# A change to a kernel

A Trainium2 kernel in Tile for eight cores. Each change is traced through the code before it is run; then its result is given, and at the end why.

## The inputs

From the reference program:

~~~python
kernel_name = 'mk_conv_preact_d2_conv_nchw384_d61436'
def setup_float32(seed: int = 0):
    np.random.seed(seed)
    _w = jnp.asarray
    def _rec_inputs():
        import jax
        import jax.numpy as jnp
        _gk = jax.random.key(0)
        x = -0.0003483 + 1 * jax.random.normal(jax.random.fold_in(_gk, 1), (1, 384, 192, 192), jnp.float32)
        return x
    x = _rec_inputs()
    def _L0_conv_setup():
        import jax, jax.numpy as jnp
        import numpy as np
        from jax import lax
        DIM = 384
        HEADS = 8
        DS = 2
        def _topk_softmax(attn, kk):
            idx = lax.top_k(attn, kk)[1]
            mask = jax.nn.one_hot(idx, attn.shape[-1], dtype=attn.dtype).sum(-2)
            return jax.nn.softmax(jnp.where(mask > 0, attn, -jnp.inf), axis=-1)
        key = jax.random.key(0)
        ks = jax.random.split(key, 6)
        d = DIM
        x = jax.random.normal(ks[0], (1, d, 192, 192), jnp.float32)
        w_qkv = jax.random.normal(ks[1], (3 * d, d), jnp.float32) * 0.02
        b_qkv = jnp.zeros((3 * d,), jnp.float32)
        w_dw = jax.random.normal(ks[2], (3 * d, 1, 3, 3), jnp.float32) * 0.1
        b_dw = jnp.zeros((3 * d,), jnp.float32)
        w_proj = jax.random.normal(ks[3], (d, d), jnp.float32) * 0.02
        b_proj = jnp.zeros((d,), jnp.float32)
        temperature = jnp.ones((HEADS, 1, 1), jnp.float32)
        a1 = jnp.array([0.2], jnp.float32)
        a2 = jnp.array([0.2], jnp.float32)
        a3 = jnp.array([0.2], jnp.float32)
        a4 = jnp.array([0.2], jnp.float32)
        return {'x': x, 'w_qkv': w_qkv, 'b_qkv': b_qkv, 'w_dw': w_dw, 'b_dw': b_dw, 'w_proj': w_proj, 'b_proj': b_proj, 'temperature': temperature, 'a1': a1, 'a2': a2, 'a3': a3, 'a4': a4}
    _L0_conv_all = _L0_conv_setup()
    _L0_conv_in = {k: v for k, v in _L0_conv_all.items() if k in ('w_qkv', 'b_qkv', 'w_dw', 'b_dw', 'w_proj', 'b_proj', 'temperature', 'a1', 'a2', 'a3', 'a4', )}
    del _L0_conv_all
    def _L1_conv_setup():
        import jax, jax.numpy as jnp
        import numpy as np
        STRIDE = 1
        PAD = 3
        def _dwconv(x, w, stride, pad):
            C = x.shape[1]
            return jax.lax.conv_general_dilated(x, w, window_strides=(stride, stride), padding=[(pad, pad), (pad, pad)], dimension_numbers=('NCHW', 'OIHW', 'NCHW'), feature_group_count=C)
        key = jax.random.key(0)
        k1, k2 = jax.random.split(key)
        x = jax.random.normal(k1, (16, 384, 64, 64), dtype=jnp.float32)
        k_sz = 7
        fan_out = 1 * k_sz * k_sz
        std = np.sqrt(2.0 / fan_out).astype(np.float32)
        weight = jax.random.normal(k2, (384, 1, k_sz, k_sz), dtype=jnp.float32) * std
        return {'x': x, 'weight': weight}
    _L1_conv_all = _L1_conv_setup()
    _L1_conv_in = {k: v for k, v in _L1_conv_all.items() if k in ('weight', )}
    del _L1_conv_all
    return {
        "x": x,
        "L0_conv_w_qkv": _L0_conv_in["w_qkv"],
        "L0_conv_b_qkv": _L0_conv_in["b_qkv"],
        "L0_conv_w_dw": _L0_conv_in["w_dw"],
        "L0_conv_b_dw": _L0_conv_in["b_dw"],
        "L0_conv_w_proj": _L0_conv_in["w_proj"],
        "L0_conv_b_proj": _L0_conv_in["b_proj"],
        "L0_conv_temperature": _L0_conv_in["temperature"],
        "L0_conv_a1": _L0_conv_in["a1"],
        "L0_conv_a2": _L0_conv_in["a2"],
        "L0_conv_a3": _L0_conv_in["a3"],
        "L0_conv_a4": _L0_conv_in["a4"],
        "L1_conv_weight": _L1_conv_in["weight"],
    }
def setup_inputs():
    return {k: jnp.asarray(v).astype(jnp.bfloat16) for k, v in setup_float32(0).items()}
~~~

## The kernel

This version passes the check below. Parts that the changes do not touch are left out, as marked.

~~~python
import numpy as np
import ml_dtypes
import concourse.bass as bass
from concourse import mybir
from concourse.libnrt import ArmIdentity, get_dma_mask_from_physical
from concourse.kernels.custom_comms.mesh import tile_mesh_allgather_device, tile_mesh_alltoall_device
BF = mybir.dt.bfloat16
F32 = mybir.dt.float32
ALU = mybir.AluOpType
ACTF = mybir.ActivationFunctionType
AX = mybir.AxisListType
GROUPS = [list(range(8))]
NPX = 12 * 192 * 192
KS = (24, 32, 36, 38)
SEGS = ((0, 1, 2), (2, 3, 4, 5), (5, 6, 7))
BLKS = ((0, 1, 2), (1, 2, 3, 4), (3, 4, 5))
SOFF = (0, 3, 7)
BOFF = (0, 192, 448)
def input_shard_spec():
    return {}
class Pack:
    def __init__(self):
        self.parts, self.n = {}, 0
    def add(self, name, a):
        a = np.asarray(a, np.float64)
        p, shape = a.shape[0], a.shape[1:]
        w = int(np.prod(shape))
        self.parts[name] = (p, shape, self.n, a.reshape(p, w))
        self.n += w
    def array(self, dt):
        out = np.zeros((128, self.n))
        for p, _, o, a in self.parts.values():
            out[:p, o:o + a.shape[1]] = a
        return np.ascontiguousarray(out).astype(dt)
    def view(self, tile, name):
        p, shape, o, a = self.parts[name]
        v = tile[0:p, o:o + a.shape[1]]
        if len(shape) == 2:
            v = v.rearrange("p (a b) -> p a b", a=shape[0])
        return v
def kernel(tc, ins, outs):
    nc = tc.nc
    pid = nc.partition_id()
    x = ins["x"][:, :, :, :].rearrange("o c h w -> (o c) h w")
    xk = x.rearrange("(k p) h w -> p k h w", p=128)
# ... lines 46 to 51 left out
    for k in range(4):
        for o_, i_ in zip(idx.ravel(), np.rot90(idx, k).ravel()):
            perm[i_, o_] += 0.25
    segm = np.zeros((128, 10)); oh48 = np.zeros((128, 3, 48)); same = np.zeros((128, 7, 128)); hsel = np.zeros((8, 3, 128))
    pairs = [(a, t) for t in range(3) for a in range(3) if set(SEGS[a]) & set(SEGS[t])]
# ... lines 57 to 65 left out
    CA = Pack()
    CA.add("eye", np.eye(128)); CA.add("ind", ind)
    CB = Pack()
    CB.add("perm", perm); CB.add("same", same); CB.add("oh48", oh48); CB.add("eye64", np.tile(np.eye(64), (2, 1)))
    CE = Pack()
    CE.add("ind", ind)
    CF = Pack()
    CF.add("segm", segm);
    CF.add("fold", np.tile(np.eye(64), (2, 1))); CF.add("hmask", hmask); CF.add("eye", np.eye(32));
# ... lines 75 to 82 left out
    AW = 207 * 7
    Ad = nc.dram_tensor("Ad", [2, 54, AW], BF)
    CC = 2
    NCH = 27
    NS = 6
    Od = nc.dram_tensor("Od", [54, 192, 192], BF)
    const = tc.sbuf_pool(name="const", bufs=1)
    cp = const.__enter__()
    s1c = tc.sbuf_pool(name="s1", bufs=1)
    s1 = s1c.__enter__()
    ET = mybir.EngineType
    msc = tc.manual_schedule(engines={ET.PE, ET.DVE, ET.Activation, ET.Pool, ET.SP})
    msc.__enter__()
    ca = cp.tile([128, CA.n], BF, name="ca")
    cb = cp.tile([128, CB.n], BF, name="cb")
    cf = cp.tile([128, CF.n], F32, name="cf")
    ce = s1.tile([128, CE.n], F32, name="ce", tag="pool")
    xs_ = cp.tile([128, 3, 24, 192], BF, name="xs_", tag="xs")
    wqkv_n = s1.tile([128, 9, 384], BF, name="wqkv_n", tag="qT")
    wp_n = s1.tile([128, 3, 384], BF, name="wp_n", tag="gda")
    hsel_f = s1.tile([8, 384], F32, name="hsel_f", tag="sgb")
    hsel_t = hsel_f[:].rearrange("h (t p) -> h t p", t=3)
    w7 = cp.tile([54, 49], BF, name="w7")
    edg = cp.tile([128, 2], F32, name="edg")
    b_q = cp.tile([128, 9], BF, name="b_q")
    b_d = cp.tile([128, 18], BF, name="b_d")
    dw = cp.tile([128, 9, 9], BF, name="dw")
    b_pj = cp.tile([128, 384], BF, name="b_pj")
    bp3 = cp.tile([128, 3], BF, name="bp3")
    b4 = cp.tile([128, 3], F32, name="b4")
    sx = cp.tile([128, 2, 3], F32, name="sx")
    bsq = cp.tile([128, 3], F32, name="bsq")
    bsh = cp.tile([128, 3, 2], BF, name="bsh")
    ey97 = cp.tile([97, 96], BF, name="ey97")
    tmp8 = cp.tile([8, 1], BF, name="tmp8")
    a_b = cp.tile([128, 4], BF, name="a_b")
    wq = ins["L0_conv_w_qkv"][:, :].rearrange("(t p) c -> p t c", p=128)
    with nc.allow_non_contiguous_dma(reason="small"):
        nc.scalar.dma_start(out=ca[:], in_=t_ca[:, :])
        for k in range(3):
            for h0, h1 in ((0, 12), (12, 24)) if k < 2 else ((0, 12), (12, 20), (20, 24)):
                nc.sync.dma_start(out=xs_[:, k, h0:h1], in_=xk[:, k, bass.ds(pid * 24 + h0, h1 - h0), :])
        nc.sync.dma_start(out=ce[:], in_=t_ce[:, :])
        nc.sync.dma_start(out=b_pj[0:32, :], in_=t_it[:, :])
        w7d = ins["L1_conv_weight"][:, :, :, :].rearrange("c a i j -> c (a i j)")
        for i in range(3):
            nc.sync.dma_start(out=wqkv_n[:, 3 * i:3 * i + 3], in_=wq[:, 3 * i:3 * i + 3])
        nc.sync.dma_start(out=w7[0:48], in_=w7d[bass.ds(pid * 48, 48), :])
        nc.sync.dma_start(out=w7[48:54], in_=w7d[bass.ds(pid * 6, 6), :])
    def late_loads():
        with nc.allow_non_contiguous_dma(reason="small"):
            yield nc.sync.dma_start(out=b_q[:], in_=ins["L0_conv_b_qkv"][:].rearrange("(t p) -> p t", p=128))
            yield nc.sync.dma_start(out=cb[:], in_=t_cb[:, :])
            yield nc.sync.dma_start(out=dw[:], in_=ins["L0_conv_w_dw"][:, :, :, :].rearrange("(t p) a i j -> p t (a i j)", p=128))
            yield nc.sync.dma_start(out=bp3[:], in_=ins["L0_conv_b_proj"][:].rearrange("(t p) -> p t", p=128))
            yield nc.sync.dma_start(out=edg[:], in_=t_edge[:, :][bass.ds(pid, 1), :].broadcast_to([128, 2]))
            yield nc.sync.dma_start(out=wp_n[:], in_=ins["L0_conv_w_proj"][:, :].rearrange("(t p) c -> p t c", p=128))
            for j in range(2):
                yield nc.sync.dma_start(out=b_d[64 * j:64 * j + 64], in_=ins["L0_conv_b_dw"][:].rearrange("(t p) -> p t", p=64))
            yield nc.sync.dma_start(out=tmp8[:], in_=ins["L0_conv_temperature"][:, :, :].rearrange("h a b -> h (a b)"))
            yield nc.sync.dma_start(out=hsel_f[:], in_=t_hs[:, :])
            yield nc.sync.dma_start(out=cf[:], in_=t_cf[:, :])
            yield nc.sync.dma_start(out=b_pj[0:96, :], in_=ins["L0_conv_b_proj"][:].rearrange("(o c) -> o c", o=1).broadcast_to([96, 384]))
            for i in range(4):
                yield nc.sync.dma_start(out=a_b[:, i:i + 1], in_=ins[f"L0_conv_a{i+1}"][:].rearrange("(o a) -> o a", o=1).broadcast_to([128, 1]))
    ey, indb = (CA.view(ca, n) for n in ("eye", "ind"))
    perm_t, ey64, same_t, oh_t = (CB.view(cb, n) for n in ("perm", "eye64", "same", "oh48"))
    ind32 = CE.view(ce, "ind")
    itt = b_pj[0:32, :]
    indTt = itt.rearrange("g (k p) -> g k p", k=3)
    segm_t, hm, ey32, fold_t = (CF.view(cf, n) for n in ("segm", "hmask", "eye", "fold"))
    ones32 = cp.tile([128, 1], F32, name="ones32")
    onesb = cp.tile([128, 104], BF, name="onesb")
    mhalf = cp.tile([128, 8], F32, name="mhalf")
    gdum = cp.tile([128, 1], F32, name="gdum")
    npxb = cp.tile([128, 1], BF, name="npxb")
    nc.vector.memset(npxb[:], 12.0)
    nc.vector.memset(ones32[:], 1.0)
    nc.vector.memset(onesb[:], 1.0)
    nc.vector.memset(mhalf[:], -0.5)
    psb_c = tc.psum_pool(name="psb", bufs=2)
    psb = psb_c.__enter__()
    psp_c = tc.psum_pool(name="psp", bufs=2)
    psp = psp_c.__enter__()
    def bankA(dt=F32):
        return psp.tile([128, 2, 512] if dt == F32 else [128, 2, 1024], dt, name="pa", tag="pa")
    def bankC():
        return psp.tile([128, 2, 512], F32, name="pa", tag="pa")
    def bankB(dt=F32):
        return psb.tile([128, 2, 512] if dt == F32 else [128, 2, 1024], dt, name="pb", tag="pb")
    dg = cp.tile([128, 81, 64], BF, name="dg")
    hs = s1.tile([128, 8, 3, 96], BF, name="hs", tag="hs")
    hr = s1.tile([128, 8, 3, 96], BF, name="hr", tag="hr")
    nc.vector.memset(hs[:], 0.0)
    Asb = s1.tile([54, 207, 7], BF, name="Asb", tag="xsT")
    nc.vector.memset(Asb[:], 0.0)
    xc = xs_[:].rearrange("p k h w -> p k (h w)")
    ps1 = bankA()
    pst = bankB()
    sq = cp.tile([128, 7, 2], F32, name="sq")
    junk = cp.tile([128, 4608], BF, name="junk", tag="Z")
    pieces = ((0, 0, 1250, 2304), (0, 2304, 3554, 4608), (1, 0, 1250, 2304), (1, 2304, 3554, 4608),
              (2, 0, 1250, 2304), (2, 2304, 3120, 3840), (2, 3840, 4240, 4608))
    def sq_sum(i):
        nc.tensor.matmul(pst[0:32, 0, 2:4], ind32[:, pieces[i][0], :], sq[:, i, :], start=(i == 0), stop=(i == 6))
    for i, (k, lo, mid, hi) in enumerate(pieces):
        for j in range(lo, hi, 128):
            nc.tensor.matmul(ps1[:, 0, 0:32], xc[:, k, j:j + 128], indb[:, k, :], start=(i == 0 and j == 0), stop=(i == 6 and j + 128 == hi))
        nc.scalar.activation(out=junk[:, lo:mid], in_=xc[:, k, lo:mid], func=ACTF.Square, accum_out=sq[:, i, 0:1])
        nc.vector.scalar_tensor_tensor(out=junk[:, mid:hi], in0=xc[:, k, mid:hi], scalar=1.0, in1=xc[:, k, mid:hi],
                                       op0=ALU.mult, op1=ALU.mult, accum_out=sq[:, i, 1:2])
    sm1 = cp.tile([128, 32], F32, name="sm1")
    nc.vector.tensor_copy(out=sm1[:], in_=ps1[:, 0, 0:32])
    for i in range(7):
        sq_sum(i)
    nc.tensor.matmul(pst[0:32, 0, 0:1], sm1[:], ones32[:], start=True, stop=True)
    pw = bankA()
    def warm(n):
        for _ in range(n):
            nc.tensor.matmul(pw[:, 0, :], ey, xc[:, 0, 0:512], start=True, stop=True)
    st1 = cp.tile([32, 2], F32, name="st1")
    nc.vector.tensor_copy(out=st1[:, 0:1], in_=pst[0:32, 0, 0:1])
    nc.vector.tensor_reduce(out=st1[:, 1:2], in_=pst[0:32, 0, 2:4], axis=AX.X, op=ALU.add)
    st1g = cp.tile([32, 8, 2], F32, name="st1g")
    tile_mesh_allgather_device(tc, st1g[:], st1[:], "R p f -> S p R f", replica_groups=GROUPS)
    wT = cp.tile([128, 3, 1152], BF, name="wT")
    for g in range(3):
        pt = bankB(BF) if g < 2 else bankA(BF)
        for t in range(3):
            for k in range(3):
                nc.tensor.transpose(pt[:, k // 2, 384 * (k % 2) + 128 * t:384 * (k % 2) + 128 * t + 128], wqkv_n[:, 3 * g + t, 128 * k:128 * k + 128], ey)
        nc.scalar.copy(out=wT[:, 0:2, 384 * g:384 * g + 384], in_=pt[:, 0, 0:768].rearrange("p (k c) -> p k c", k=2))
        nc.scalar.copy(out=wT[:, 2, 384 * g:384 * g + 384], in_=pt[:, 1, 0:384])
    s1s = cp.tile([32, 2], F32, name="s1s")
    ag1_done = nc.vector.tensor_reduce(out=s1s[:], in_=st1g[:].rearrange("p r f -> p f r"), axis=AX.X, op=ALU.add)
    mr1 = cp.tile([32, 2], F32, name="mr1")
    v1 = cp.tile([32, 2], F32, name="v1")
    nc.vector.scalar_tensor_tensor(out=v1[:, 0:1], in0=s1s[:, 0:1], scalar=-1.0 / NPX / NPX, in1=s1s[:, 0:1], op0=ALU.mult, op1=ALU.mult)
    nc.vector.tensor_scalar(out=v1[:, 1:2], in0=s1s[:, 1:2], scalar1=1.0 / NPX, scalar2=1e-5, op0=ALU.mult, op1=ALU.add)
    nc.vector.tensor_tensor(out=v1[:, 0:1], in0=v1[:, 0:1], in1=v1[:, 1:2], op=ALU.add)
    nc.gpsimd.tensor_tensor(out=mr1[:, 1:2], in0=v1[:, 0:1], in1=mhalf[0:32, 0:1], op=ALU.pow)
    nc.vector.tensor_scalar(out=mr1[:, 0:1], in0=s1s[:, 0:1], scalar1=1.0 / NPX, scalar2=None, op0=ALU.mult)
    pch = bankB()
    mr1h = cp.tile([32, 2, 2], BF, name="mr1h")
    nc.vector.tensor_copy(out=mr1h[:, 0], in_=mr1[:])
    nc.vector.tensor_tensor(out=mr1h[:, 1], in0=mr1[:], in1=mr1h[:, 0], op=ALU.subtract)
    for k in range(3):
        for f in range(2):
            nc.tensor.matmul(pch[:, 0, 2 * k:2 * k + 2], indTt[:, k, :], mr1h[:, f], start=(f == 0), stop=(f == 1))
    warm(1)
    pt = bankB(BF)
    nc.tensor.transpose(pt[0:49, 0, 0:54], w7[:], ey[0:54, 0:54])
    warm(1)
    late = late_loads()
    first_late = next(late)
    tc.add_manual_dep(first_late.ins, ag1_done.ins.name, mybir.DependencyInfo(mybir.DependencyClass.Sync, mybir.DependencyReason.DATA), reason="later loads behind the first exchange")
    for _ in late:
        pass
    chn = cp.tile([128, 3, 2], F32, name="chn")
    nc.vector.tensor_copy(out=chn[:].rearrange("p k f -> p (k f)"), in_=pch[:, 0, 0:6])
    mhl = cp.tile([128, 3, 2], BF, name="mhl")
    bias = cp.tile([128, 9], F32, name="bias")
    def scale_w(a, z):
        for k in range(3):
            nc.vector.tensor_scalar(out=wT[:, k, a:z], in0=wT[:, k, a:z], scalar1=chn[:, k, 1:2], scalar2=None, op0=ALU.mult)
    def mk_bias(a, z):
        pbi = bankB()
        for t in range(a, z):
            for k in range(3):
                nc.tensor.matmul(pbi[:, 0, 2 * t:2 * t + 2], wT[:, k, 128 * t:128 * t + 128], mhl[:, k, :], start=(k == 0), stop=(k == 2))
        nc.vector.tensor_reduce(out=bias[:, a:z], in_=pbi[:, 0, 2 * a:2 * z].rearrange("p (t f) -> p t f", f=2), axis=AX.X, op=ALU.add)
        nc.vector.tensor_tensor(out=bias[:, a:z], in0=b_q[:, a:z], in1=bias[:, a:z], op=ALU.subtract)
# ... lines 255 to 258 left out
    w7T = cp.tile([49, 54], BF, name="w7T")
    nc.vector.tensor_copy(out=w7T[:], in_=pt[0:49, 0, 0:54])
    qkp = s1.tile([128, 6, 14, 98], BF, name="qkp", tag="pool")
    evc = tc.sbuf_pool(name="ev", bufs=2)
    evp = evc.__enter__()
    def pads(tt):
        nc.vector.memset(tt[:, :, :, 0:1], 0.0)
        nc.vector.memset(tt[:, :, :, 97:98], 0.0)
    pads(qkp)
    def exchange(grp, hr, t0=0, nt=3):
        ts = slice(t0, t0 + nt)
        nc.vector.tensor_copy(out=hs[:, bass.ds((pid + 7) % 8, 1), ts, :], in_=grp[:, :, 1, 1:97].unsqueeze(1))
        nc.vector.tensor_copy(out=hs[:, bass.ds((pid + 1) % 8, 1), ts, :], in_=grp[:, :, 12, 1:97].unsqueeze(1))
        tile_mesh_alltoall_device(tc, hr[:, :, ts].rearrange("p r t w -> p r (t w)"), hs[:, :, ts].rearrange("p r t w -> p r (t w)"), replica_groups=GROUPS)
    def halos(grp, hr, t0=0, nt=3):
        ts = slice(t0, t0 + nt)
        nc.vector.tensor_scalar(out=grp[:, :, 0, 1:97].unsqueeze(1), in0=hr[:, bass.ds((pid + 7) % 8, 1), ts, :], scalar1=edg[:, 0:1], scalar2=None, op0=ALU.mult)
        return nc.vector.tensor_scalar(out=grp[:, :, 13, 1:97].unsqueeze(1), in0=hr[:, bass.ds((pid + 1) % 8, 1), ts, :], scalar1=edg[:, 1:2], scalar2=None, op0=ALU.mult)
    def qkv_tile(t, dst, hook=None, grp=None, hrx=None, first=None, bank0=None, mid=None):
        for n, u in enumerate((0, 5, 1, 2, 3, 4)):
            pq = bank0() if bank0 and n == 0 else bankA()
            for k in range(3):
                for i in range(2):
                    rr = 4 * u + 2 * i
                    nc.tensor.matmul(pq[:, i, 0:384], wT[:, k, 128 * t:128 * t + 128], xs_[:, k, rr:rr + 2, :].rearrange("p h w -> p (h w)"),
                                     start=(k == 0), stop=(k == 2))
            if first and n == 0:
                first()
            ev = evp.tile([128, 2, 2, 192], BF, name="ev")
            nc.scalar.activation(out=ev[:].rearrange("p a b w -> p a (b w)"), in_=pq[:, :, 0:384], func=ACTF.Identity, bias=bias[:, t:t + 1])
            vm = evp.tile([128, 2, 192], BF, name="vm", bufs=1)
            nc.vector.tensor_tensor(out=vm[:], in0=ev[:, :, 0, :], in1=ev[:, :, 1, :], op=ALU.max)
            if mid:
                mid()
            nc.vector.tensor_tensor(out=dst[:, 1 + 2 * u:3 + 2 * u, 1:97], in0=vm[:, :, 0::2], in1=vm[:, :, 1::2], op=ALU.max)
            if grp is not None and n == 1:
                exchange(grp, *hrx)
            if hook:
                hook()
            yield
    def run(units):
        for _ in units:
            pass
    def dw_tile(t, src, out, o0, act=(0,), qs=(0, 1)):
        for q in qs:
            ps = bankB()
            for tap in range(9):
                di, dj = tap // 3, tap % 3
                for i in range(2):
                    for j in range(2):
                        r0 = 6 * q + 3 * j + di
                        nc.tensor.matmul(ps[64 * j:64 * j + 64, i, 0:288], dg[64 * i:64 * i + 64, 9 * t + tap, :],
                                         src[64 * i:64 * i + 64, r0:r0 + 3, dj:dj + 96], start=(tap == 0), stop=(tap == 8))
            fs = slice(288 * q, 288 * q + 288)
            for i in range(2):
                b_ = bd32[:, 2 * t + i:2 * t + i + 1]
                if q in act:
                    nc.scalar.activation(out=out[:, o0 + i, fs], in_=ps[:, i, 0:288], func=ACTF.Identity, bias=b_)
                else:
                    nc.vector.tensor_scalar(out=out[:, o0 + i, fs], in0=ps[:, i, 0:288], scalar1=b_, scalar2=None, op0=ALU.add)
    xs2v = s1.tile([128, 3, 12, 192], BF, name="xs2v", tag="qT")
    xs2 = cp.tile([128, 3, 12, 96], BF, name="xs2", tag="Z")
    n0 = [0]
    def first_tile():
        n0[0] += 1
        n = n0[0]
        if n == 1:
            scale_w(128, 1152)
        elif n == 4:
            mk_bias(1, 9)
        elif n in (5, 7, 9):
            k = n // 2 - 2
            nc.vector.tensor_tensor(out=xs2v[:, k], in0=xs_[:, k, 0::2, :], in1=xs_[:, k, 1::2, :], op=ALU.add)
        elif n in (11, 12, 13, 16, 17, 18):
            h, k = (0, n - 11) if n < 14 else (1, n - 16)
            hr_ = slice(6 * h, 6 * h + 6)
            if n == 11:
                nc.vector.tensor_scalar(out=b4[:], in0=bp3[:], scalar1=4.0, scalar2=None, op0=ALU.mult)
            nc.vector.scalar_tensor_tensor(out=xs2[:, k, hr_], in0=xs2v[:, k, hr_, 0::2], scalar=b4[:, k:k + 1], in1=xs2v[:, k, hr_, 1::2],
                                           op0=ALU.add, op1=ALU.add, accum_out=sx[:, h, k:k + 1])
    xsT = s1.tile([96, 8, 12, 48], BF, name="xsT", tag="xsT")
    def mk_xsT(r0):
        pt = bankB(BF)
        for r in range(4):
            for k in range(3):
                c0 = 512 * (r % 2) + 128 * k
                nc.tensor.transpose(pt[0:96, r // 2, c0:c0 + 128], xs2[:, k, r0 + r, :], ey)
        for h in range(2):
            o_ = xsT[:, :, r0 + 2 * h:r0 + 2 * h + 2, :].rearrange("p s r c -> p r s c")
            for r in range(2):
                i_ = pt[0:96, h, 512 * r:512 * r + 384].rearrange("p (s c) -> p s c", s=8)
                if h == 0:
                    nc.scalar.mul(out=o_[:, r], in_=i_, mul=0.5)
                else:
                    nc.vector.tensor_scalar(out=o_[:, r], in0=i_, scalar1=0.5, scalar2=None, op0=ALU.mult)
    n4 = [0]
    bd32 = cp.tile([128, 18], F32, name="bd32")
    tm8 = cp.tile([8, 1], F32, name="tm8")
    tmp_c = cp.tile([128, 3], F32, name="tmp_c")
    wpT = cp.tile([128, 3, 384], BF, name="wpT")
    def later_tile():
        n4[0] += 1
        n = n4[0]
        if n in (3, 5, 8):
            mk_xsT({3: 0, 5: 4, 8: 8}[n])
        if n == 1:
            nc.vector.tensor_copy(out=tm8[:], in_=tmp8[:])
            nc.vector.tensor_copy(out=bd32[:], in_=b_d[:])
            nc.vector.tensor_copy(out=ey97[:], in_=ey[0:97, 0:96])
            nc.vector.memset(ey97[96:97, :], 1.0)
        if n == 14:
            nc.vector.scalar_tensor_tensor(out=bsq[:], in0=b4[:], scalar=-576.0, in1=sx[:, 0], op0=ALU.mult, op1=ALU.add)
            nc.vector.tensor_tensor(out=bsq[:], in0=bsq[:], in1=sx[:, 1], op=ALU.add)
            nc.vector.scalar_tensor_tensor(out=bsq[:], in0=bsq[:], scalar=0.5, in1=b4[:], op0=ALU.mult, op1=ALU.mult)
            nc.vector.tensor_copy(out=bsh[:, :, 0], in_=bsq[:])
            nc.vector.tensor_tensor(out=bsh[:, :, 1], in0=bsq[:], in1=bsh[:, :, 0], op=ALU.subtract)
        if n == 6:
            ptp = bankB()
            for t in range(3):
                nc.tensor.matmul(ptp[:, 0, t:t + 1], hsel_t[:, t, :], tm8[:], start=True, stop=True)
            nc.vector.tensor_copy(out=tmp_c[:], in_=ptp[:, 0, 0:3])
        if n == 10:
            pt = bankB(BF)
            for k in range(3):
                for t in range(3):
                    c0 = 384 * k + 128 * t
                    nc.tensor.transpose(pt[:, c0 // 1024, c0 % 1024:c0 % 1024 + 128], wp_n[:, t, 128 * k:128 * k + 128], ey)
            wpf = wpT[:].rearrange("p k o -> p (k o)")
            nc.vector.tensor_copy(out=wpf[:, 0:1024], in_=pt[:, 0, :])
            nc.vector.tensor_copy(out=wpf[:, 1024:1152], in_=pt[:, 1, 0:128])
        if n == 13:
            halos(qkp[:, 0:3], hr)
    q0 = qkv_tile(0, qkp[:, 0], first_tile)
    for _ in range(3):
        next(q0)
    p7 = bankB()
    nc.tensor.matmul(p7[0:54, 0, 0:49], w7T[:], perm_t, start=True, stop=True)
    for d in range(7):
        nc.vector.tensor_copy(out=Asb[:, 103 + 3 - d, :], in_=p7[0:54, 0, 7 * d:7 * d + 7])
    for b in range(2):
        nc.sync.dma_start(out=Ad[b], in_=Asb[:].rearrange("c u d -> c (u d)"))
    Adh = Ad[:, :, :].tensor
    def toeplitz(T, slot, c):
        src = bass.AP(Adh, c * AW + 103 * 7, [[54 * AW - 52 * 7, 2], [-7, 52], [1, 728]])
        return nc.sync.dma_start(out=T[:, slot].rearrange("p m d -> p (m d)"), in_=src)
    nc.gpsimd.tensor_tensor(out=dg[:], in0=ey64.unsqueeze(1).broadcast_to([128, 81, 64]),
                            in1=dw[:].rearrange("p t f -> p (t f)").unsqueeze(2).broadcast_to([128, 81, 64]), op=ALU.mult)
    xh = x.rearrange("c h w -> h c w")
    xr = cp.tile([104, 48, 2, 200], BF, name="xr")
    nc.gpsimd.memset(xr[:, :, :, 0:4], 0.0)
    nc.gpsimd.memset(xr[:, :, :, 196:200], 0.0)
    nc.gpsimd.memset(xr[0:4, :, 0, 4:196], 0.0)
    nc.gpsimd.memset(xr[96:104, :, 1, 4:196], 0.0)
    T1 = cp.tile([104, 24, 104, 7], BF, name="T1")
    def behind(dma, ins):
        tc.add_manual_dep(dma.ins, ins.ins.name, mybir.DependencyInfo(mybir.DependencyClass.Sync, mybir.DependencyReason.DATA), reason="bulk load behind an exchange")
    for q in range(8):
        cs = slice(6 * q, 6 * q + 6)
        nc.sync.dma_start(out=xr[4:104, cs, 0, 4:196], in_=xh[0:100, bass.ds(pid * 48 + 6 * q, 6), :])
        nc.sync.dma_start(out=xr[0:100, cs, 1, 4:196], in_=xh[92:192, bass.ds(pid * 48 + 6 * q, 6), :])
    for c in range(24):
        toeplitz(T1, c, c)
    run(q0)
    run(qkv_tile(1, qkp[:, 1], first_tile))
    run(qkv_tile(2, qkp[:, 2], first_tile, grp=qkp[:, 0:3], hrx=(hr,)))
    run(qkv_tile(3, qkp[:, 3], later_tile))
    run(qkv_tile(4, qkp[:, 4], later_tile))
    run(qkv_tile(5, qkp[:, 5], later_tile, grp=qkp[:, 3:6], hrx=(hr,)))
    qk_h = cp.tile([128, 12, 576], BF, name="qk_h", tag="Z")
    qkT = s1.tile([96, 6, 2, 768], BF, name="qkT", tag="qT")
    def flip(t):
        for i in range(2):
            pt = bankA(BF)
            for u in range(6):
                nc.tensor.transpose(pt[0:96, 0, 128 * u:128 * u + 128], qk_h[:, 2 * t + i, 96 * u:96 * u + 96], ey)
            o_ = qkT[:, :, :, 128 * t + 64 * i:128 * t + 64 * i + 64]
            i_ = pt[0:96, 0, 0:768].rearrange("p (u j c) -> p u j c", j=2, c=64)
            (nc.vector.tensor_copy if i == 0 else nc.scalar.copy)(out=o_, in_=i_)
    ssq = s1.tile([128, 2, 6], F32, name="ssq")
    jsq = s1.tile([128, 2, 576], BF, name="jsq", tag="gda")
    def squares(t):
        nc.scalar.activation(out=jsq[:, 0], in_=qk_h[:, 2 * t], func=ACTF.Square, accum_out=ssq[:, 0, t:t + 1])
        nc.vector.scalar_tensor_tensor(out=jsq[:, 1], in0=qk_h[:, 2 * t + 1], scalar=1.0, in1=qk_h[:, 2 * t + 1], op0=ALU.mult, op1=ALU.mult,
                                       accum_out=ssq[:, 1, t:t + 1])
    for t in range(6):
        dw_tile(t, qkp[:, t], qk_h, 2 * t)
        if t:
            flip(t - 1)
            if t < 5:
                squares(t - 1)
        if t == 0:
            halos(qkp[:, 3:6], hr)
    vp = s1.tile([128, 3, 14, 98], BF, name="vp", tag="pool")
    pads(vp)
    smg, nu, hold = [], [0], [None]
    gate = {"pow": 6, "norms": 9, "prk": 10, "exp": 17}
    def step(k, n=99):
        for _ in range(k):
            if gate.get(hold[0], 0) > n:
                break
            hold[0] = next(smg[0], None)
    def mid():
        if nu[0] >= 3:
            step(1, nu[0] + 1)
    def hook():
        nu[0] += 1
        n = nu[0]
        if n == 13:
            halos(vp[:, 0:2], hrv, 0, 2)
        if n >= 4:
            step(4, n)
    gv = []
    def last_flip():
        flip(5)
        squares(4)
        squares(5)
    v6 = qkv_tile(6, vp[:, 0], hook, bank0=bankB, mid=mid, first=last_flip)
    next(v6)
    qf = qkT[:].rearrange("p u j c -> p (u j) c")
    psS, psN = bankB(), bankB()
    so = 0
    for t in range(3):
        k0, kn = 384 + 48 * SEGS[t][0], 48 * len(SEGS[t])
        for n in range(12):
            nc.tensor.matmul(psS[:, 0, so:so + kn], qf[:, n, 128 * t:128 * t + 128], qf[:, n, k0:k0 + kn], start=(n == 0), stop=(n == 11))
        so += kn
    for i in range(2):
        nc.tensor.matmul(psN[64 * i:64 * i + 64, 0, 0:6], fold_t, ssq[:, i, :], start=True, stop=True)
    pay = s1.tile([128, 150], F32, name="pay", tag="gda")
    sg = s1.tile([128, 10, 48], F32, name="sg", tag="sgb")
    nc.vector.tensor_tensor(out=sg[:], in0=psS[:, 0, 0:480].rearrange("p (s d) -> p s d", d=48), in1=segm_t.unsqueeze(2).broadcast_to([128, 10, 48]), op=ALU.mult)
    for t in range(3):
        nc.vector.tensor_reduce(out=pay[:, 48 * t:48 * t + 48], in_=sg[:, SOFF[t]:SOFF[t] + len(SEGS[t])].rearrange("p s d -> p d s"), axis=AX.X, op=ALU.add)
    nc.vector.tensor_copy(out=pay[:, 144:150], in_=psN[:, 0, 0:6])
    payg = s1.tile([128, 8, 150], F32, name="payg", tag="hr")
    tile_mesh_allgather_device(tc, payg[:], pay[:], "R p f -> S p R f", replica_groups=GROUPS)
    bdA = s1.tile([128, 640], BF, name="bdA")
    nc.vector.memset(bdA[:], 0.0)
    def softmax():
        def bc(ap, n):
            return ap.unsqueeze(2).broadcast_to([128, 3, n])
        smx = s1.tile([128, 2100], F32, name="smx", tag="qT")
        so_ = [0]
        def small(a, b=None):
            w = a * (b or 1)
            v = smx[:, so_[0]:so_[0] + w]
            so_[0] += w
            return v.rearrange("p (a b) -> p a b", a=a) if b else v
        S = small(150)
        nc.vector.tensor_reduce(out=S[:], in_=payg[:].rearrange("p r f -> p f r"), axis=AX.X, op=ALU.add)
# ... lines 509 to 511 left out
        rn = small(2, 3)
        nc.gpsimd.tensor_tensor(out=rn[:].rearrange("p a j -> p (a j)"), in0=S[:, 144:150], in1=mhalf[:, 0:6], op=ALU.pow)
        yield "pow"
        rh = s1.tile([128, 2, 3], BF, name="rh")
        nc.vector.tensor_copy(out=rh[:, 0], in_=rn[:, 1])
        nc.vector.tensor_tensor(out=rh[:, 1], in0=rn[:, 1], in1=rh[:, 0], op=ALU.subtract)
        dk = s1.tile([128, 2, 3, 48], BF, name="dk")
        nc.vector.tensor_tensor(out=dk[:], in0=oh_t.unsqueeze(1).broadcast_to([128, 2, 3, 48]), in1=rh[:].unsqueeze(3).broadcast_to([128, 2, 3, 48]), op=ALU.mult)
        nc.vector.scalar_tensor_tensor(out=rn[:, 0], in0=rn[:, 0], scalar=-1.0, in1=tmp_c[:], op0=ALU.mult, op1=ALU.mult)
        L0 = small(3, 48)
        nc.vector.tensor_tensor(out=L0[:], in0=S[:, 0:144].rearrange("p (j f) -> p j f", j=3), in1=bc(rn[:, 0], 48), op=ALU.mult)
        yield "norms"
        prk = bankB()
        for t in range(3):
            pl = [(i, a) for i, (a, tt) in enumerate(pairs) if tt == t]
            for n, (i, a) in enumerate(pl):
                for f in range(2):
                    nc.tensor.matmul(prk[:, 0, 48 * t:48 * t + 48], same_t[:, i, :], dk[:, f, a, :], start=(n == 0 and f == 0), stop=(n == len(pl) - 1 and f == 1))
        yield "prk"
        D = small(3, 80)
        N, srt = D[:, :, 0:48], D[:, :, 48:80]
        nc.vector.tensor_tensor(out=N, in0=L0[:], in1=prk[:, 0, 0:144].rearrange("p (j f) -> p j f", j=3), op=ALU.mult)
        yield
        wk = small(3, 48)
        for it in range(4):
            for j in range(3):
                src = N[:, j] if it == 0 else wk[:, j]
                nc.vector.max(out=srt[:, j, 8 * it:8 * it + 8], in_=src)
                yield
                if it < 3:
                    nc.vector.match_replace(out=wk[:, j], in_to_replace=srt[:, j, 8 * it:8 * it + 8], in_values=src, imm_value=-1e30)
                    yield
        mn = small(3, 1)
        nc.vector.tensor_reduce(out=mn[:, :, 0], in_=N, axis=AX.X, op=ALU.min)
        yield
        X = small(3, 80)
        nc.vector.tensor_tensor(out=X[:], in0=D[:], in1=mn[:].broadcast_to([128, 3, 80]), op=ALU.subtract)
        yield
        mk = small(4, 144)
        for i, kk in enumerate(KS):
            th = srt[:, :, 48 - kk:49 - kk].broadcast_to([128, 3, 48])
            nc.vector.tensor_tensor(out=mk[:, i].rearrange("p (j f) -> p j f", j=3), in0=N, in1=th, op=ALU.is_le)
            yield "exp" if i == 3 else None
        nc.scalar.activation(out=X[:], in_=X[:], func=ACTF.Exp, scale=-1.0)
        yield
        Z = small(4, 3)
# ... lines 558 to 560 left out
        for i in (3, 2, 1, 0):
            hi = 48 + 48 - KS[i]
            P_ = small(3)
# ... lines 564 to 569 left out
        yield
        nc.vector.tensor_tensor(out=Z[:], in0=Z[:], in1=a_b[:].unsqueeze(2).broadcast_to([128, 4, 3]), op=ALU.mult)
        yield
        acc = small(3, 48)
        m3 = [mk[:, i].rearrange("p (j f) -> p j f", j=3) for i in range(4)]
        for i in range(4):
            nc.vector.tensor_tensor(out=acc[:] if i == 0 else m3[i], in0=m3[i], in1=bc(Z[:, i], 48), op=ALU.mult)
            yield
            if i:
                nc.vector.tensor_tensor(out=acc[:], in0=acc[:], in1=m3[i], op=ALU.add)
                yield
        nc.vector.tensor_tensor(out=acc[:], in0=acc[:], in1=X[:, :, 0:48], op=ALU.mult)
        yield
        for t in range(3):
            ns = len(SEGS[t])
            o0 = BOFF[t] + 48 * SEGS[t][0] - 64 * BLKS[t][0]
            nc.vector.tensor_tensor(out=bdA[:, o0:o0 + 48 * ns].rearrange("p (s d) -> p s d", d=48), in0=acc[:, t].unsqueeze(1).broadcast_to([128, ns, 48]),
                                    in1=segm_t[:, SOFF[t]:SOFF[t] + ns].unsqueeze(2).broadcast_to([128, ns, 48]), op=ALU.mult)
            yield
    smg.append(softmax())
    hrv = s1.tile([128, 8, 3, 96], BF, name="hrv", tag="hr")
# ... lines 591 to 595 left out
    T2 = cp.tile([104, 24, 104, 7], BF, name="T2", tag="xs")
    for c in range(24):
        toeplitz(T2, c, 24 + c)
    vd = cp.tile([128, 6, 576], BF, name="vd", tag="Z")
# ... lines 600 to 607 left out
    st1r = cp.tile([104, 2, 32], F32, name="st1r")
# ... lines 609 to 612 left out
    AT = s1.tile([128, 10, 128], BF, name="AT", tag="hr")
    bdp = s1.tile([128, 10, 2, 64], BF, name="bdp", tag="hs")
    nc.vector.tensor_copy(out=bdp[:], in_=bdA[:].rearrange("p (b c) -> p b c", c=64).unsqueeze(2).broadcast_to([128, 10, 2, 64]))
    pt = bankA(BF)
# ... lines 617 to 621 left out
    g = s1.tile([128, 3, 2, 576], BF, name="g", tag="pool")
    PT = s1.tile([96, 8, 12, 54], BF, name="PT", tag="qT")
    gsum = s1.tile([128, 3, 2], F32, name="gsum")
# ... lines 625 to 634 left out
    PTr = cp.tile([97, 100, 54], BF, name="PTr", tag="Z")
# ... lines 636 to 638 left out
    st2m = cp.tile([104, 8, 5], F32, name="st2m")
    st2v = cp.tile([104, 8, 5], F32, name="st2v")
    st2mg = cp.tile([104, 8, 5], F32, name="st2mg")
    st2vg = cp.tile([104, 8, 5], F32, name="st2vg")
    def stats(r):
        nc.tensor.matmul(psm[0:104, 0, 0:384], onesb[0:96, :], tP[:, :, r, :], start=(r == 0), stop=(r == 11))
    def totals(out, src, f):
        red = cp.tile([104, 32], F32, name=f"red{f}")
        nc.vector.tensor_reduce(out=red[:], in_=src.rearrange("p (g c) -> p g c", c=12), axis=AX.X, op=ALU.add)
        yield
        nc.vector.scalar_tensor_tensor(out=out[:, :, 0:4], in0=red[:].rearrange("p (s g) -> p s g", g=4), scalar=4.0,
                                       in1=st1r[:, f].rearrange("p (s g) -> p s g", g=4), op0=ALU.mult, op1=ALU.add)
        yield
        nc.vector.tensor_copy(out=out[:, :, 4].rearrange("p (g d) -> p g d", d=2), in_=out[:, 0, 0:4].unsqueeze(2).broadcast_to([104, 4, 2]))
    ccx = tc.collective(replica_groups=GROUPS, shared_outs=[PTr[:], st2mg[:], st2vg[:]], sems=5)
    cc = ccx.__enter__()
    xs_sems, got_p = list(cc.sems), []
    def a2a(out, src):
        sem = xs_sems.pop(0)
        inc = cc.remote_dma_broadcast_einops(out, src, remote_sem=sem, rearrange="R P S F -> S P R F")
        return lambda: cc.wait_inc(sem, inc, acquire=[out])
    with nc.allow_non_contiguous_dma(reason="small"):
        for c0, cn in ((0, 48), (48, 6)):
            nc.sync.dma_start(out=PTr[96:97, 2:98, c0:c0 + cn], in_=ins["L0_conv_b_proj"][:][bass.ds(pid * cn, cn)].rearrange("(a o c) -> a o c", a=1, o=1).broadcast_to([1, 96, cn]))
    for m in range(6):
        r = 2 * m
        two = bankB()
        ps = [two[0:96, 0, 0:384], two[0:96, 1, 0:384] if m < 5 else bankC()[0:96, 0, 0:384]]
# ... lines 667 to 678 left out
        if m == 0:
            gh = s1.tile([128, 3], BF, name="gh")
            gt = s1.tile([128, 3], F32, name="gt")
# ... lines 682 to 703 left out
    mr2 = cp.tile([104, 2, 5], F32, name="mr2")
    nc.vector.tensor_reduce(out=mr2[:, 0], in_=st2mg[:].rearrange("p r f -> p f r"), axis=AX.X, op=ALU.add)
    nc.vector.tensor_scalar(out=mr2[:, 0], in0=mr2[:, 0], scalar1=1.0 / NPX, scalar2=None, op0=ALU.mult)
    nm = cp.tile([104, 2, 5], F32, name="nm")
# ... lines 708 to 716 left out
    msq = cp.tile([104, 5], F32, name="msq")
    s2v = cp.tile([104, 5], F32, name="s2v")
    def second_moment():
        nc.vector.tensor_tensor(out=msq[:], in0=mr2[:, 0], in1=mr2[:, 0], op=ALU.mult)
        nc.vector.tensor_scalar(out=msq[:], in0=msq[:], scalar1=-1.0, scalar2=1e-5, op0=ALU.mult, op1=ALU.add)
        nc.vector.tensor_reduce(out=s2v[:], in_=st2vg[:].rearrange("p r f -> p f r"), axis=AX.X, op=ALU.add)
        nc.vector.scalar_tensor_tensor(out=s2v[:], in0=s2v[:], scalar=1.0 / NPX, in1=msq[:], op0=ALU.mult, op1=ALU.add)
        for cs in (slice(0, 1), slice(1, 5)):
            nc.gpsimd.tensor_tensor(out=mr2[:, 1, cs], in0=s2v[:, cs], in1=mhalf[0:104, cs], op=ALU.pow)
    pd2 = s1.tile([97, 2, 100, 2, CC], BF, name="pd2", tag="hs")
    PDs, pus = {}, {}
    def dup(q):
        c0 = CC * q
        PD = pd2[:, q] if q < 2 else pd.tile([97, 100, 2, CC], BF, name="PD")[:]
        nc.scalar.copy(out=PD, in_=PTr[:, :, c0:c0 + CC].unsqueeze(2).broadcast_to([97, 100, 2, CC]))
        PDs[q] = PD.rearrange("p l d c -> p (l d) c")
    def where(q):
        c0 = CC * q
        if c0 < 48:
            return c0, c0 // 12, (T1, c0) if c0 < 24 else (T2, c0 - 24)
        return c0 - 48, 4, (T1, c0 - 48)
    def spread(q, n=2):
        pu = bankB()
        for i in range(min(n, NCH - q)):
            PDf = PDs.pop(q + i)
            for c in range(CC):
                for b in range(2):
                    o0 = 192 * c + 96 * b
                    nc.tensor.matmul(pu[0:104, i, o0:o0 + 96], PDf[:, 96 * b:96 * b + 104, c], ey97[:], start=True, stop=True)
            pus[q + i] = pu[0:104, i]
    def prep(q):
        x0, gq, _ = where(q)
        pu = pus.pop(q)
        for c in range(CC):
            for b in range(2):
                o0 = 192 * c + 96 * b
                xv = xr[:, x0 + c, b, 4:196].rearrange("p (w d) -> p w d", d=2)
                nc.vector.scalar_tensor_tensor(out=xv, in0=xv, scalar=nm[:, b, gq:gq + 1], op0=ALU.subtract, op1=ALU.add,
                                               in1=pu[:, o0:o0 + 96].unsqueeze(2).broadcast_to([104, 96, 2]))
                yield
# ... lines 757 to 785 left out
    CE_ = CC * 288
    Ls = [lp.tile([128, 7, CE_], BF, name=f"L{i}") for i in range(NS)]
# ... lines 788 to 791 left out
    def arms(engine):
        for arm in tc.SwitchCoreId([engine], n=128):
            r = arm.logical % 8
            peers = [next(a for a in (ArmIdentity(k, n=128) for k in range(128)) if a.logical == arm.logical - r + i) for i in range(8)]
            yield arm, r, peers
    def conv(q):
        x0, gq, (T, t0) = where(q)
        o = s2.tile([104, CC, 2, 192], BF, name="o")
        if q == 0:
            dup(3)
        for c in range(CC):
            pc = psp.tile([128, 512], F32, name="pc")
# ... lines 804 to 806 left out
            tt = s2.tile([104, 2, 192], BF, name="tt")
# ... lines 808 to 822 left out
    dummy = cp.tile([1, 8], F32, name="dummy")
    nc.vector.memset(dummy[:], 0.0)
    with tc.collective(replica_groups=GROUPS, shared_outs=[t[:] for t in Ls], sems=2 * NS) as cc:
        credit = cc.sems[NS:]
        def send(q):
            c0, L, sem = CC * q, Ls[q % NS], cc.sems[q % NS]
            for arm, r, peers in arms(ET.Pool):
                if r:
                    if q >= NS:
                        cc.wait_inc(credit[q % NS], 2, block_collective=True)
                    mask = get_dma_mask_from_physical(int(arm) % 128, int(peers[0]) % 128)
                    src = Od[c0:c0 + CC, :, :].rearrange("c h w -> (c h w)").rearrange("(p f) -> p f", p=128)
# ... lines 835 to 839 left out
        def land(q):
            c0, L = CC * q, Ls[q % NS]
            for arm, r, peers in arms(ET.SP):
                if r == 0:
                    nc.sync.dma_start(out=(ovl[1:8, c0:c0 + CC] if c0 < 48 else ovx[1:8, c0 - 48:c0 - 48 + CC]).rearrange("r c f -> r (c f)").rearrange("r (p f) -> p r f", p=128), in_=L[:])
            if q + NS < NCH:
                for arm, r, peers in arms(ET.Pool):
                    if r == 0:
                        cc.remote_sem_update_broadcast(credit[q % NS], release=[L[:]])
                        cc.wait_inc(credit[q % NS], 2, acquire_for_writing=[dummy[:]])
# ... lines 850 to 862 left out
~~~

## The check

Each version is built for the chip and then run in the instruction-level simulator with its race detector on. The run must end, and the outputs must be finite and agree with the reference within bounds. A version can fail by a data race, a semaphore race, a deadlock, NaN or inf, wrong values, a read of memory that it has not written, or a refusal by the build. The simulator fills memory that was never written with NaN and refuses most reads of bytes that still belong to an earlier tile. Tile gives a tile its slot at its first write; tiles of one tag take their slots in the order in which the code first writes them, while other ready work may be reordered; a deadlock over slots is found when the kernel is built.

## Change 1, to the kernel above

~~~diff
--- before.py
+++ after.py
@@ -170,7 +170,7 @@
         return psp.tile([128, 2, 512], F32, name="pa", tag="pa")
     def bankB(dt=F32):
         return psb.tile([128, 2, 512] if dt == F32 else [128, 2, 1024], dt, name="pb", tag="pb")
-    dg = cp.tile([128, 81, 64], BF, name="dg")
+    dg = cp.tile([128, 72, 64], BF, name="dg")
     hs = s1.tile([128, 8, 3, 96], BF, name="hs", tag="hs")
     hr = s1.tile([128, 8, 3, 96], BF, name="hr", tag="hr")
     nc.vector.memset(hs[:], 0.0)
@@ -307,7 +307,7 @@
                 for i in range(2):
                     for j in range(2):
                         r0 = 6 * q + 3 * j + di
-                        nc.tensor.matmul(ps[64 * j:64 * j + 64, i, 0:288], dg[64 * i:64 * i + 64, 9 * t + tap, :],
+                        nc.tensor.matmul(ps[64 * j:64 * j + 64, i, 0:288], dg[64 * i:64 * i + 64, 9 * t - 9 + tap, :],
                                          src[64 * i:64 * i + 64, r0:r0 + 3, dj:dj + 96], start=(tap == 0), stop=(tap == 8))
             fs = slice(288 * q, 288 * q + 288)
             for i in range(2):
@@ -316,7 +316,11 @@
                     nc.scalar.activation(out=out[:, o0 + i, fs], in_=ps[:, i, 0:288], func=ACTF.Identity, bias=b_)
                 else:
                     nc.vector.tensor_scalar(out=out[:, o0 + i, fs], in0=ps[:, i, 0:288], scalar1=b_, scalar2=None, op0=ALU.add)
-    xs2v = s1.tile([128, 3, 12, 192], BF, name="xs2v", tag="qT")
+    qx = s1.tile([128, 9216], BF, name="qx", tag="qT")
+    xs2v = qx[:, 0:6912].rearrange("p (k r w) -> p k r w", k=3, r=12)
+    acc0 = qx[:, 6912:9216].bitcast(F32).rearrange("p (r w) -> p r w", r=12)
+    dwf = cp.tile([128, 9], F32, name="dwf")
+    bn0 = cp.tile([128, 1], F32, name="bn0")
     xs2 = cp.tile([128, 3, 12, 96], BF, name="xs2", tag="Z")
     n0 = [0]
     def first_tile():
@@ -356,9 +360,40 @@
     tm8 = cp.tile([8, 1], F32, name="tm8")
     tmp_c = cp.tile([128, 3], F32, name="tmp_c")
     wpT = cp.tile([128, 3, 384], BF, name="wpT")
+    def xr_part(k):
+        cs, b = slice(12 * (k // 2), 12 * (k // 2) + 12), k % 2
+        nc.vector.memset(xr[:, cs, b, 0:4], 0.0)
+        nc.vector.memset(xr[:, cs, b, 196:200], 0.0)
+        nc.vector.memset(xr[0:4, cs, 0, 4:196] if b == 0 else xr[96:104, cs, 1, 4:196], 0.0)
+        for q in (2 * (k // 2), 2 * (k // 2) + 1):
+            cs = slice(6 * q, 6 * q + 6)
+            if b == 0:
+                nc.sync.dma_start(out=xr[4:104, cs, 0, 4:196], in_=xh[0:100, bass.ds(pid * 48 + 6 * q, 6), :])
+            else:
+                nc.sync.dma_start(out=xr[0:100, cs, 1, 4:196], in_=xh[92:192, bass.ds(pid * 48 + 6 * q, 6), :])
+    qkh = []
+    def dw_pool(taps):
+        for tap in taps:
+            src = qkp[:, 0, tap // 3:tap // 3 + 12, tap % 3:tap % 3 + 96]
+            if tap == 0:
+                nc.gpsimd.tensor_scalar(out=acc0, in0=src, scalar1=dwf[:, 0:1], scalar2=bn0[:], op0=ALU.mult, op1=ALU.add)
+            else:
+                out = acc0 if tap < 8 else qkh[0][:, 0:2].rearrange("p a f -> p (a f)").rearrange("p (r w) -> p r w", r=12)
+                nc.gpsimd.scalar_tensor_tensor(out=out, in0=src, scalar=dwf[:, tap:tap + 1], in1=acc0, op0=ALU.mult, op1=ALU.add)
     def later_tile():
         n4[0] += 1
         n = n4[0]
+        if n in (1, 2, 4, 6, 7, 9, 11, 12):
+            xr_part((1, 2, 4, 6, 7, 9, 11, 12).index(n))
+        if n == 2:
+            halos(qkp[:, 0:3], hr)
+            nc.vector.tensor_copy(out=dwf[:], in_=dw[:, 0])
+            for i in range(2):
+                nc.vector.tensor_copy(out=bn0[64 * i:64 * i + 64], in_=bd32[64 * i:64 * i + 64, i:i + 1])
+            dw_pool(range(8))
+        if n == 9:
+            qkh.append(cp.tile([128, 12, 576], BF, name="qk_h", tag="Z"))
+            dw_pool((8,))
         if n in (3, 5, 8):
             mk_xsT({3: 0, 5: 4, 8: 8}[n])
         if n == 1:
@@ -386,8 +421,6 @@
             wpf = wpT[:].rearrange("p k o -> p (k o)")
             nc.vector.tensor_copy(out=wpf[:, 0:1024], in_=pt[:, 0, :])
             nc.vector.tensor_copy(out=wpf[:, 1024:1152], in_=pt[:, 1, 0:128])
-        if n == 13:
-            halos(qkp[:, 0:3], hr)
     q0 = qkv_tile(0, qkp[:, 0], first_tile)
     for _ in range(3):
         next(q0)
@@ -401,21 +434,13 @@
     def toeplitz(T, slot, c):
         src = bass.AP(Adh, c * AW + 103 * 7, [[54 * AW - 52 * 7, 2], [-7, 52], [1, 728]])
         return nc.sync.dma_start(out=T[:, slot].rearrange("p m d -> p (m d)"), in_=src)
-    nc.gpsimd.tensor_tensor(out=dg[:], in0=ey64.unsqueeze(1).broadcast_to([128, 81, 64]),
-                            in1=dw[:].rearrange("p t f -> p (t f)").unsqueeze(2).broadcast_to([128, 81, 64]), op=ALU.mult)
+    nc.gpsimd.tensor_tensor(out=dg[:], in0=ey64.unsqueeze(1).broadcast_to([128, 72, 64]),
+                            in1=dw[:, 1:9].rearrange("p t f -> p (t f)").unsqueeze(2).broadcast_to([128, 72, 64]), op=ALU.mult)
     xh = x.rearrange("c h w -> h c w")
     xr = cp.tile([104, 48, 2, 200], BF, name="xr")
-    nc.gpsimd.memset(xr[:, :, :, 0:4], 0.0)
-    nc.gpsimd.memset(xr[:, :, :, 196:200], 0.0)
-    nc.gpsimd.memset(xr[0:4, :, 0, 4:196], 0.0)
-    nc.gpsimd.memset(xr[96:104, :, 1, 4:196], 0.0)
     T1 = cp.tile([104, 24, 104, 7], BF, name="T1")
     def behind(dma, ins):
         tc.add_manual_dep(dma.ins, ins.ins.name, mybir.DependencyInfo(mybir.DependencyClass.Sync, mybir.DependencyReason.DATA), reason="bulk load behind an exchange")
-    for q in range(8):
-        cs = slice(6 * q, 6 * q + 6)
-        nc.sync.dma_start(out=xr[4:104, cs, 0, 4:196], in_=xh[0:100, bass.ds(pid * 48 + 6 * q, 6), :])
-        nc.sync.dma_start(out=xr[0:100, cs, 1, 4:196], in_=xh[92:192, bass.ds(pid * 48 + 6 * q, 6), :])
     for c in range(24):
         toeplitz(T1, c, c)
     run(q0)
@@ -424,30 +449,39 @@
     run(qkv_tile(3, qkp[:, 3], later_tile))
     run(qkv_tile(4, qkp[:, 4], later_tile))
     run(qkv_tile(5, qkp[:, 5], later_tile, grp=qkp[:, 3:6], hrx=(hr,)))
-    qk_h = cp.tile([128, 12, 576], BF, name="qk_h", tag="Z")
+    qk_h = qkh[0]
     qkT = s1.tile([96, 6, 2, 768], BF, name="qkT", tag="qT")
     def flip(t):
         for i in range(2):
             pt = bankA(BF)
             for u in range(6):
                 nc.tensor.transpose(pt[0:96, 0, 128 * u:128 * u + 128], qk_h[:, 2 * t + i, 96 * u:96 * u + 96], ey)
-            o_ = qkT[:, :, :, 128 * t + 64 * i:128 * t + 64 * i + 64]
-            i_ = pt[0:96, 0, 0:768].rearrange("p (u j c) -> p u j c", j=2, c=64)
+            if t == 0:
+                o_ = qkT[:, 3 * i:3 * i + 3, :, 0:128]
+                i_ = pt[0:96, 0, 0:768].rearrange("p (j u c) -> p u j c", u=3, c=128)
+            else:
+                o_ = qkT[:, :, :, 128 * t + 64 * i:128 * t + 64 * i + 64]
+                i_ = pt[0:96, 0, 0:768].rearrange("p (u j c) -> p u j c", j=2, c=64)
             (nc.vector.tensor_copy if i == 0 else nc.scalar.copy)(out=o_, in_=i_)
     ssq = s1.tile([128, 2, 6], F32, name="ssq")
     jsq = s1.tile([128, 2, 576], BF, name="jsq", tag="gda")
+    nc.vector.memset(ssq[:], 0.0)
     def squares(t):
+        if t == 0:
+            for i in range(2):
+                ps_ = slice(64 * i, 64 * i + 64)
+                nc.scalar.activation(out=jsq[ps_].rearrange("p a f -> p (a f)"), in_=qk_h[ps_, 0:2].rearrange("p a f -> p (a f)"), func=ACTF.Square,
+                                     accum_out=ssq[ps_, i, 0:1])
+            return
         nc.scalar.activation(out=jsq[:, 0], in_=qk_h[:, 2 * t], func=ACTF.Square, accum_out=ssq[:, 0, t:t + 1])
         nc.vector.scalar_tensor_tensor(out=jsq[:, 1], in0=qk_h[:, 2 * t + 1], scalar=1.0, in1=qk_h[:, 2 * t + 1], op0=ALU.mult, op1=ALU.mult,
                                        accum_out=ssq[:, 1, t:t + 1])
-    for t in range(6):
+    halos(qkp[:, 3:6], hr)
+    for t in range(1, 6):
         dw_tile(t, qkp[:, t], qk_h, 2 * t)
-        if t:
-            flip(t - 1)
-            if t < 5:
-                squares(t - 1)
-        if t == 0:
-            halos(qkp[:, 3:6], hr)
+        flip(t - 1)
+        if t < 5:
+            squares(t - 1)
     vp = s1.tile([128, 3, 14, 98], BF, name="vp", tag="pool")
     pads(vp)
     smg, nu, hold = [], [0], [None]
~~~

### Trace

1. Hunks, in order.
 (a) `dg` shrinks from 81 to 72 blocks.
 (b) `dw_tile` indexes `9 * t - 9 + tap`.
 (c) `xs2v` becomes a view of a new `qx` (tag qT), with `acc0` an F32 view of its tail; `dwf` and `bn0` are added.
 (d) `xr_part`, `dw_pool` and new `later_tile` branches are added; `qk_h` (tag Z) is created at n == 9; the first `halos` moves from n == 13 to n == 2.
 (e) The `dg` product uses `dw[:, 1:9]`; the Pool memsets and the loads of `xr` leave their old place.
 (f) `flip(0)` and `squares(0)` get their own forms, `ssq` is zeroed, the loop starts at t = 1, and the second `halos` comes before it.

2. `dg` indices. At t = 1, tap 0 the index is 0, which holds `dw[:, 1]`, tap 0. At t = 5, tap 8 it is 44. For a v tile t = 8 it is 71, the last of 72. The loop never calls t = 0. The calls for v lie in omitted lines; `dw_tile` itself covers t = 6 to 8. In the product, `dw[:, 1:9]` flattened is 72 wide, as both broadcasts are.

3. `qx` geometry. `xs2v` takes 3·12·192 = 6912 elements. The tail has 9216 − 6912 = 2304 bf16, that is 1152 F32 = 12·96. Its byte offset is 13824, a multiple of 4. The tile is 18432 bytes, equal to `qkT` (6·2·768 bf16), so the slot does not grow. `dg` gives back 1152 bytes, far more than `dwf` and `bn0` need.

4. Order of tag qT: `wqkv_n`, `qx` (first written at first_tile n = 5), `qkT` in `flip(0)`. The last access to `qx` is tap 8 reading `acc0`, and `flip(0)` reads the `qk_h` which that tap writes. No wait points backwards.

5. Does `qk_h` take the Z slot while `xs2` is still needed? `xs2` is written through first_tile n = 18 and read by `mk_xsT` at later n = 3, 5, 8 with r0 = 0, 4, 8, all 12 rows. `qkh.append(...)` and `dw_pool((8,))` come at n == 9. Tap 8 on Pool waits for PE transposes issued at n = 8, and those wait on no later Pool work. After tap 8 the next printed Pool-bound exchange is in tile 5, n = 14. The order holds, and `n == 14` reads `sx`, not `xs2`.

6. Inputs of the Pool taps. At n == 2 `bn0` reads `bd32`; `nc.vector.tensor_copy(out=bd32[:], in_=b_d[:])` ran at n == 1. `b_d[64j+c, T]` is the bias of channel 64T+c, so `bd32[64i+c, i]` is that of channel 64i+c. `dw[:, 0]` holds channel p in partition p, matching `qkp[:, 0]`. The scalars are F32 [128, 1] and every operand is in SBUF, so GpSimd's lack of a PSUM port does not matter. Whether each Pool form exists in the builder is not something the Trainium skill says for `scalar_tensor_tensor`; this remains a small risk.

7. Taps by hand. Tap 0 reads rows 0:12, columns 0:96; tap 4 rows 1:13, columns 1:97; tap 8 rows 2:14, columns 2:98, inside [14, 98]. Rows 0 and 13 come from `halos(qkp[:, 0:3], hr)` just before, and columns 0 and 97 from `pads(qkp)`. Taps 1 to 7 update `acc0` element by element in place. The Trainium skill's warning that consecutive Pool instructions are no barrier between Q7 cores concerns reads of another core's partitions; here each partition reads only itself, so each core's share depends on that same core.

8. Early halo. The exchange of tiles 0 to 2 is issued inside tile 2 at its second unit. At later n = 2 DVE waits for it, but its hs copies stand earlier on DVE, so every core sends before it waits. The second exchange into `hr` is in tile 5, after this read. The second `halos`, now before the loop, likewise follows its own exchange.

9. `xr` coverage. The tuple index gives k = 0..7 at n = 1, 2, 4, 6, 7, 9, 11, 12. k = 0: cs 0:12, b = 0, q = 0, 1. k = 5: cs 24:36, b = 1, q = 4, 5. k = 7: cs 36:48, b = 1, q = 6, 7. Everything is covered once. For b = 1, partitions 96:104 are zeroed and the load then overwrites 96:100; both touch the same tile, so Tile orders them. `xh` and `xr` are closures bound before tile 3 runs. On SP the only compute that the loads can wait for is the DVE memsets at the same n, and these precede the tile 5 exchange. Printed users of `xr`, such as `prep`, come much later; the omitted statistics lines also stand after the loop.

10. Layout of `qk_h` for t = 0. Flat pixel 576i + 96u is image row 6i + u, all 128 channels in partitions. For t ≥ 1, `dw_tile` puts row 6q + 3j + r in partition group j, so `qkT[:, u, j]` is row 6(u//3) + 3j + u%3. Row 6i + u must thus go to u' = 3i + u%3, j = u//3. The new view `"p (j u c) -> p u j c"` with u = 3, written to `qkT[:, 3 * i:3 * i + 3, :, 0:128]`, does this: i = 0, u = 4 goes to u' = 1, j = 1, which is row 0 + 3 + 1 = 4; i = 1, u = 5 goes to u' = 5, j = 1, row 11. q and k pixels therefore pair up.

11. Norms. `psN[64i+c, t]` is `ssq[c, i, t] + ssq[64+c, i, t]` through `fold_t`. For t = 0 the whole sum sits at `ssq[64i+c, i, 0]` and its partner must be zero. `nc.vector.memset(ssq[:], 0.0)` precedes both ACT writes on the same tile. Without it the partner would be NaN; it closes the question. `squares(0)` runs in the loop at t = 1; 1 to 3 follow, then 4 and 5 in `last_flip`. `jsq` at 64 partitions × 1152 matches its input, and tag gda passes from `wp_n` (last read n == 10) as before.

12. PSUM: two `bankB` tiles fewer are taken by dropping t = 0; the pool rotates by release, and no code names a fixed bank.

13. Weighing. Indices, row mapping, bias, norms and both shared slots agree. The riskiest new access is tap 8 writing `qk_h` early in the Z slot, closed by the last `mk_xsT` at n = 8 before the tile is created at n == 9. What remains is acceptance of the Pool instruction forms and of the bitcast view, with nothing printed against them. The forecast is a pass.

Verdict before the run: it passes the check (chance of passing: 80 in 100).

### Result

The version was refused by the build.

~~~text
ValueError: I-769: Engine Pool is invalid for TensorScalarPtr instruction. Must be DVE. A scalar_tensor_tensor runs only on the Vector engine (DVE), and the compiler refuses the program. Use nc.vector.scalar_tensor_tensor
~~~

## Trying a fix

The message refuses an instruction of kind TensorScalarPtr on Pool and names `scalar_tensor_tensor` as a call that only DVE takes; it names no line. Step 6 left exactly this form open as a small risk. The change's only such call on Pool is the else branch of `dw_pool`, which runs for taps 1 to 7 at n == 2 and for tap 8 at n == 9. A repair needs a Pool multiply and a Pool add with an F32 product between them. Moving the taps to DVE, as the message offers, would drop the aim. A new 4608-byte product tile would exceed the 1152 bytes that `dg` gave back. `qx[:, 0:2304]` is free instead: `xs2v` is last read in `first_tile` at n == 18.

~~~diff
--- before.py
+++ after.py
@@ -320,4 +320,5 @@
     xs2v = qx[:, 0:6912].rearrange("p (k r w) -> p k r w", k=3, r=12)
     acc0 = qx[:, 6912:9216].bitcast(F32).rearrange("p (r w) -> p r w", r=12)
+    prod0 = qx[:, 0:2304].bitcast(F32).rearrange("p (r w) -> p r w", r=12)
     dwf = cp.tile([128, 9], F32, name="dwf")
     bn0 = cp.tile([128, 1], F32, name="bn0")
@@ -380,5 +381,6 @@
             else:
                 out = acc0 if tap < 8 else qkh[0][:, 0:2].rearrange("p a f -> p (a f)").rearrange("p (r w) -> p r w", r=12)
-                nc.gpsimd.scalar_tensor_tensor(out=out, in0=src, scalar=dwf[:, tap:tap + 1], in1=acc0, op0=ALU.mult, op1=ALU.add)
+                nc.gpsimd.tensor_scalar(out=prod0, in0=src, scalar1=dwf[:, tap:tap + 1], scalar2=None, op0=ALU.mult)
+                nc.gpsimd.tensor_tensor(out=out, in0=prod0, in1=acc0, op=ALU.add)
     def later_tile():
         n4[0] += 1
~~~

The multiply has the form of tap 0, which the code issues ahead of the refused call, and the kernel already runs `tensor_tensor` on Pool. `prod0` is 1152 F32 values inside `qx`, adds no bytes and stays clear of `acc0`; Tile orders its reuse behind the reads of `xs2v`. Each partition reads only itself. The remaining risks are a Pool refusal of pointer scalars and a fault that the refused build hid. A pass is more likely than not. Chance of passing: 75 in 100.

The patched version passed the check.

The run confirms that Pool takes `tensor_tensor` on these F32 operands and `tensor_scalar` with a pointer scalar, for tap 0 and for the new products, and that the early `halos`, the Z slot and the row mapping pass the check. The patch cures the fault for the check; it was not run on a chip. It gives up only the fused form: each of taps 1 to 8 is now two Pool instructions. No other printed call needs mending.

## Why change 1 failed

The deciding rule is the build's own: it ties every `scalar_tensor_tensor` to the Vector engine, whatever its ALU operations and the dtypes, shapes and memory of its operands. Before the change nothing met the rule. Tile 0's taps ran as matmuls in `dw_tile`, and every printed fused call stood on `nc.vector`. Eight refused calls came with the change, and one is enough. Tap 0's `tensor_scalar` was never at fault.

On a chip. The build refuses this version, so no program exists and nothing reaches a chip.

The trace in hindsight. Step 6 saw the instruction, left the question of its form on Pool open and called that "a small risk". Step 13 kept it open with "nothing printed against them" and still forecast a pass at 80. F32 scalars and placement in SBUF, which step 6 did test, do not settle whether an engine accepts an instruction.

The printed code gave a strong hint: `v1`, `xs2`, `bsq`, `rn`, `s2v` and `prep` all use `nc.vector.scalar_tensor_tensor`, while the printed Pool compute of the passing kernel is only `tensor_tensor` and `memset`. A form with no Pool precedent, issued eight times, deserved far more weight. The hint is not a proof, since tap 0's `tensor_scalar` on Pool had no printed precedent either and was accepted. No line printed before the run states the rule.

Step 13 named tap 8's early write to `qk_h` as the riskiest access, but the patched version keeps that write at n == 9 and passes. Step 7's point that each partition reads only itself also holds for the split taps, of which taps 1 to 7 still update `acc0` in place. The index, row-mapping and norm arithmetic of steps 2, 3, 9, 10 and 11 recounts correctly.

To carry over. When a change moves a fused operation such as `scalar_tensor_tensor` to `nc.gpsimd`, check that Pool accepts that instruction before checking shapes and order; legal memory and dtypes do not show it.
